# A change to a kernel

A Trainium2 kernel in raw Bass. Each change is traced through the code before it is run; then its result is given, and at the end why.

## The inputs

From the reference program:

~~~python
kernel_name = 'mk_flamingo_gated_d1_seqx_r4_26d503'
~~~

The reference program's inputs, by name, type and shape:

~~~text
x: float32 [4, 512, 512]
ctx_1024: float32 [4, 512, 256]
g_xattn: float32 [1]
g_ffn: float32 [1]
L0_xattn_in_proj_w: float32 [512, 256]
L0_xattn_conv_w: float32 [512, 4]
L0_xattn_conv_b: float32 [512]
L0_xattn_x_proj_w: float32 [48, 512]
L0_xattn_dt_proj_w: float32 [512, 16]
L0_xattn_dt_proj_b: float32 [512]
L0_xattn_A_log: float32 [512, 16]
L0_xattn_D: float32 [512]
L0_ffn_gate_weight: float32 [64, 512]
L0_ffn_inv_mapping: int32 [8, 8]
L0_ffn_mask_up_W: float32 [8, 512, 8]
L0_ffn_gate_W: float32 [8, 352, 512]
L0_ffn_gate_qa: float32 [8, 8, 8, 512]
L0_ffn_gate_qb: float32 [8, 8, 352, 8]
L0_ffn_gate_scale: float32 [8, 352]
L0_ffn_up_W: float32 [8, 352, 512]
L0_ffn_up_qa: float32 [8, 8, 8, 512]
L0_ffn_up_qb: float32 [8, 8, 352, 8]
L0_ffn_up_scale: float32 [8, 352]
L0_ffn_down_W: float32 [8, 512, 352]
L0_ffn_down_qa: float32 [8, 8, 8, 352]
L0_ffn_down_qb: float32 [8, 8, 512, 8]
L0_ffn_down_scale: float32 [8, 512]
L0_ffn_sh_gate_W: float32 [704, 512]
L0_ffn_sh_up_W: float32 [704, 512]
L0_ffn_sh_down_W: float32 [512, 704]
~~~

## The kernel

This version passes the check below. Parts that the changes do not touch are left out, as marked.

~~~python
from contextlib import ExitStack
import concourse.bass as bass
from concourse import mybir
F32 = mybir.dt.float32
F32R = mybir.dt.float32r
I32 = mybir.dt.int32
ALU = mybir.AluOpType
ACT = mybir.ActivationFunctionType
AX_X = mybir.AxisListType.X
P = 128
B, L, H = 4, 512, 512
HC = H // P
LC = L // P
DM = 256
NS, DR, TAPS = 16, 16, 4
NF, NK, NR = 8, 8, 8
# ... lines 17 to 19 left out
I = 352
IC = 3
IW = [min(P, I - P * m) for m in range(IC)]
NX = NF + 2
# ... lines 24 to 34 left out
def gated_ssm_moe(nc, x, ctxT, gu, dd, pre, rr, cst, inv, out):
    with ExitStack() as ctx:
        def sb(name, shape, dt=F32):
            return ctx.enter_context(nc.sbuf_tensor(name, shape, dt))
        def sem(name):
            return ctx.enter_context(nc.semaphore(name))
# ... lines 41 to 57 left out
        xu = sb("xu", [P, LC, H])
# ... lines 59 to 66 left out
        aw_h, aw_l = sb("aw_h", [P, L], F32R), sb("aw_l", [P, L], F32R)
        daw_s = sb("daw_s", [P, L], F32R)
        tt = sb("tt", [P, 2, L])
        hh, hl = sb("hh", [P, IC, L], F32R), sb("hl", [P, IC, L], F32R)
# ... lines 71 to 73 left out
        s_st = sb("s_st", [P, L], F32R)
        b_rep, c_rep = sb("b_rep", [P, 2, L]), sb("c_rep", [P, 2, L])
        sel = sb("sel", [P, 4, P], F32R)
        dA = sb("dA", [P, 2, L])
        wt = sb("wt", [P, 2, L])
# ... lines 79 to 94 left out
        b_q, b_g0, b_u0, b_g1, b_u1, b_d0, b_d1, b_s = [bank("b_" + n) for n in
# ... lines 96 to 100 left out
        dma_cst, dma_gu, dma_d, dma_r, dma_x, dma_ctx = (
            sem(n) for n in ("dma_cst", "dma_gu", "dma_d", "dma_r", "dma_x", "dma_ctx"))
        dma_out = sem("dma_out")
        set_dve, set_act = (
            sem(n) for n in ("set_dve", "set_act"))
        pool_scale_d, act_hi_d, dve_lo_d, pool_scale_r, act_hi_r, dve_lo_r = (
            sem(n) for n in ("pool_scale_d", "act_hi_d", "dve_lo_d", "pool_scale_r", "act_hi_r", "dve_lo_r"))
        act_hi_gu, pool_lo_g, pool_lo_u, act_mu, act_rsel = (
            sem(n) for n in ("act_hi_gu", "pool_lo_g", "pool_lo_u", "act_mu", "act_rsel"))
        dve_mu = sem("dve_mu")
        pe_qa, pe_gu, pe_wr, pe_xe, pe_dqa, pe_dn = (
            sem(n) for n in ("pe_qa", "pe_gu", "pe_wr", "pe_xe", "pe_dqa", "pe_dn"))
        pe_rep, act_ws, dve_ws, act_wrc, dve_xt, act_xe = (
            sem(n) for n in ("pe_rep", "act_ws", "dve_ws", "act_wrc", "dve_xt", "act_xe"))
        dve_xe, dve_aw, act_aw, dve_awl, act_daw, dve_daw = (
            sem(n) for n in ("dve_xe", "dve_aw", "act_aw", "dve_awl", "act_daw", "dve_daw"))
        act_tanh, dve_g2, dve_h, act_hh, dve_hl, dve_dn = (
            sem(n) for n in ("act_tanh", "dve_g2", "dve_h", "act_hh", "dve_hl", "dve_dn"))
        act_y = sem("act_y")
        dve_sel, act_rep, act_da, pool_dbu, dve_scan, dve_p = (
            sem(n) for n in ("dve_sel", "act_rep", "act_da", "pool_dbu", "dve_scan", "dve_p"))
        y_added = sem("y_added")
        act_hi_in, dve_lo_in, act_hi_x, pool_lo_x, act_d_u = (
            sem(n) for n in ("act_hi_in", "dve_lo_in", "act_hi_x", "pool_lo_x", "act_d_u"))
# ... lines 125 to 132 stand in the diff
            sem(n) for n in ("act_ln", "dve_y"))
        dve_stat, act_sqrt, dve_zh, act_tz, dve_z, dve_y3 = (
            sem(n) for n in ("dve_stat", "act_sqrt", "dve_zh", "act_tz", "dve_z", "dve_y3"))
        pe_yt, dve_x1, act_x1 = (
            sem(n) for n in ("pe_yt", "dve_x1", "act_x1"))
        dve_xn, pe_xnT, act_xnT, pe_lg = (
            sem(n) for n in ("dve_xn", "pe_xnT", "act_xnT", "pe_lg"))
        dve_rt, act_ex, pe_wdT, act_wdT, pe_fl, dve_ft = (
            sem(n) for n in ("dve_rt", "act_ex", "pe_wdT", "act_wdT", "pe_fl", "dve_ft"))
        act_fe, pe_sT, act_sr, act_sT, dve_sT = (
            sem(n) for n in ("act_fe", "pe_sT", "act_sr", "act_sT", "dve_sT"))
        def a_(b, e):
            return NX * b + e
        def r_(b, e):
            return NF * b + e
        def x_(b, e):
            return (NF + 1) * b + e
        def d_loaded(b, e):
            return 11 * b + 2 + e + (0 if isinstance(b, int) and b == B - 1 else 1)
# ... lines 152 to 158 left out
        def col(t, i, n=1):
            return t[:, bass.ds(i, n)] if not isinstance(i, int) else t[:, i:i + n]
        ROUTE_STEPS, FLAT_STEPS, STAT_STEPS = 17, 11, 17
        SETUP_DVE = 9
        ctx_h, ctx_l = [aw_h, daw_s], [aw_l, ws]
        u_h = [hh[:, 0, :], hh[:, 1, :], hh[:, 2, :], aw_h[:]]
# ... lines 165 to 171 stand in the diff
            return ((w_h, v_h), (w_h, v_l), (w_l, v_h))
        block = ctx.enter_context(nc.Block())
        @block.sync
        def _(sp):
# ... lines 176 to 184 left out
            def load_pre():
                sp.dma_start(raw_d[:, 0:PRE_ALL], pre).then_inc(dma_d, 16)
            def of_batch(t, b):
                return t[b] if isinstance(b, int) else t[bass.ds(b, 1)].rearrange("a p n -> (a p) n")
            def load_x(b):
                src = x[b] if isinstance(b, int) else x[bass.ds(b, 1)].rearrange("a l h -> (a l) h")
                sp.dma_start(xu[:], src.rearrange("(c p) h -> p c h", p=P)).then_inc(dma_x, 16)
            def load_ctx(b):
                sp.wait_ge(dve_scan, PRIME + 64 * b)
                sp.dma_start(dA[:], of_batch(ctxT, b)).then_inc(dma_ctx, 16)
            def next_d(b, e, after):
                sp.wait_ge(dve_lo_d, a_(b, e) + 1)
# ... lines 197 to 238 left out
            def batch(b, after):
                last = after is None
# ... lines 241 to 263 left out
            sp.wait_ge(dma_out, 16 * (B + 1))
        @block.tensor
        def _(pe):
            mm = nc.tensor.matmul
            def replicate(nb, e, k):
                pe.wait_ge(dve_sel, ssm_rep(nb, e, k) + 1)
                pe.wait_ge(act_rep, ssm_rep(nb, e, k) + 1)
                mm(b_s[:], sel[:, k, :], s_st[:], start=True, stop=True).then_inc(pe_rep, 1)
            def in_proj(nb):
# ... lines 273 to 277 left out
                else:
                    pe.wait_ge(dve_dn, LC * NX * (nb - 1) + 1)
# ... lines 280 to 287 left out
            def x_proj(nb):
# ... lines 289 to 300 stand in the diff
                    mm(b_dt[m][:], d_h[:, o:o + P], s_st[:], start=True, stop=False)
                    mm(b_dt[m][:], d_l[0:DR, o:o + P], s_st[0:DR, :], start=False, stop=True).then_inc(pe_dt, 1)
# ... lines 303 to 345 left out
            def wrep(r):
                pe.wait_ge(act_rsel, r + 1)
                mm(b_q[:], r_sel[:], soft_s[:], start=True, stop=True).then_inc(pe_wr, 1)
            def delta_xe(r, dn_before, h_before):
                pe.wait_ge(dve_mu, r + 1)
                pe.wait_ge(dve_ws, r + 1)
                pe.wait_ge(act_ws, r + 1)
                pe.wait_ge(dve_dn, dn_before)
                for c in range(HC):
# ... lines 355 to 361 stand in the diff
                    pe.wait_ge(dve_lo_r, r + 1)
# ... lines 363 to 371 left out
                    pe.wait_ge(dve_xe, HC * xi + HC)
# ... lines 373 to 378 stand in the diff
                        if m == 0:
                            pe.wait_ge((pool_lo_g, pool_lo_u)[j], a + 1)
                        n = 0
                        for c in range(HC):
                            cols = slice(m * P, m * P + IW[m])
# ... lines 384 to 393 stand in the diff
                        cols = slice(R_QB + m * P, R_QB + m * P + IW[m])
                        for k, (w, v) in enumerate(((r_h, aw_h), (r_h, aw_l), (r_l, aw_h))):
                            for j, out_b in ((0, bg[m]), (1, bu[m])):
# ... lines 397 to 405 stand in the diff
                        if m < IC - 1:
# ... lines 407 to 409 left out
                def adapter_a(m):
                    pe.wait_ge(dve_hl, IC * a + m + 1)
# ... lines 412 to 419 left out
                def down(tc, ms=range(IC)):
                    t = slice(tc * P, (tc + 1) * P)
                    for m in ms:
# ... lines 423 to 429 left out
                        if m == IC - 1 and not routed:
                            i.then_inc(pe_dn, 1)
                def adapter_b(tc):
                    t = slice(tc * P, (tc + 1) * P)
                    mm(bd[tc][:], daw_s[:, t], d_h[:, D_QB:D_QB + H], start=False, stop=False)
                    mm(bd[tc][:], daw_s[0:HALF, t], d_l[0:HALF, D_QB:D_QB + H],
                       start=False, stop=True).then_inc(pe_dn, 1)
                pe.wait_ge(dve_lo_d, a_(b, e) + 1)
                if routed:
# ... lines 439 to 443 left out
                    if nxt:
                        pe.wait_ge(dve_xt, HC * (r + 1) + 2)
                    down(1, range(IC - 1))
                    adapter_a(IC - 1)
# ... lines 448 to 454 stand in the diff
                    for tc in range(3):
# ... lines 456 to 461 stand in the diff
                    pe.wait_ge(dve_hl, IC * a + IC - 1)
                    down(0, range(IC - 1))
                    down(1, range(IC - 1))
                    pe.wait_ge(dve_hl, IC * a + IC)
# ... lines 466 to 468 left out
                    if start and e == NX - 1:
                        weights_transposed(b + 1)
                    down(3)
# ... lines 472 to 477 stand in the diff
                mm(four[dc][:], ident, y[:, dc, :], start=True, stop=False, skip_group_check=True)
            replicate(0, 0, 0)
            replicate(0, 0, 1)
# ... lines 481 to 494 left out
            def bridge(b, pre):
                places(b)
# ... lines 497 to 513 stand in the diff
                body(b, NF + 1, last, False, False, False, not last)
            y_transposed(0, range(LC))
            xn_transposed(0, range(HC))
            logits(0)
# ... lines 518 to 528 stand in the diff
                return nc.scalar.activation(out_, in_, func, **k)
            def rounded(out_, in_):
                return f(out_, in_, ACT.Copy)
            def split_d(loaded, routed, pe_ready, r=None):
                act.wait_ge(dma_d, 16 * loaded)
                if r is not None:
                    act.wait_ge(pool_scale_d, r + 1)
                for s_, v in pe_ready:
                    act.wait_ge(s_, v)
                n = D_SPLIT if routed else IC * H
                rounded(d_h[:, 0:n], raw_d[:, 0:n]).then_inc(act_hi_d, 1)
            def mu_conv(k, first):
                act.wait_ge(dma_r, 16 * (k + 1))
                if not first:
                    act.wait_ge(dve_daw, k)
                raw = raw_r[:, R_MU:R_MU + H]
                rounded(rnd[:], raw).then_inc(act_mu, 1)
                act.wait_ge(act_mu, 2 * k + 1)
                f(raw, raw, ACT.Copy, scale=cs[:, C_MB:C_MB + 1]).then_inc(act_mu, 1)
                if not first:
                    act.wait_ge(pe_wr, k)
                rounded(r_sel[:], raw_r[:, R_SEL:R_SEL + P]).then_inc(act_rsel, 1)
# ... lines 551 to 555 left out
            def split_gu(k, a_done, js=range(2)):
                act.wait_ge(dma_gu, 16 * (k + 1))
                if a_done is not None:
                    act.wait_ge(pe_gu, a_done)
                for j in js:
                    rounded(gu_h[:, j], raw_gu[:, j * HC * I:(j + 1) * HC * I].rearrange("p (c i) -> p c i", c=HC)
                            ).then_inc(act_hi_gu, 1)
            def rep_copy(nb, e, k):
                act.wait_ge(pe_rep, ssm_rep(nb, e, k) + 1)
                n = 16 * nb + 2 * e + k // 2
                if k % 2 == 0:
                    act.wait_ge(pool_dbu, 4 * n + 4)
                    dst = b_rep[:, k // 2, :]
                else:
                    act.wait_ge(dve_p, 4 * n + 4)
                    dst = c_rep[:, k // 2, :]
                f(dst, b_s[:], ACT.Copy).then_inc(act_rep, 1)
            def exp_tile(nb, e, j):
                t = ssm_tile(nb, e, j)
                if j == 0:
                    act.wait_ge(dve_y, nb + 1)
                act.wait_ge(dve_scan, t + 1)
                dc, k = j % 4, j // 4
                f(dA[:, j % 2, :], delta[:, dc, :], ACT.Exp,
                  scale=col(a_neg, 2 * e + (dc * NS + k))).then_inc(act_da, 1)
            def wr_copy(r):
                act.wait_ge(pe_wr, r + 1)
                act.wait_ge(dve_mu, r + 1)
                f(wr_n[:], b_q[:], ACT.Copy).then_inc(act_ws, 1)
                rounded(rnd[HALF:P, :], b_q[HALF:P, :]).then_inc(act_ws, 1)
                rounded(ws[0:HALF, :], b_q[0:HALF, :]).then_inc(act_ws, 1)
# ... lines 587 to 591 left out
            def round_ctx(nb):
                act.wait_ge(dma_ctx, 16 * (nb + 1))
                for c in range(DM // P):
                    rounded(ctx_h[c][:], dA[:, c, :]).then_inc(act_ctx, 1)
            def split_pre(nb):
# ... lines 597 to 600 left out
                else:
                    act.wait_ge(pe_dn, LC * NX * (nb - 1) + 1)
                rounded(d_h[:, 0:PRE_XP], raw_d[:, 0:PRE_XP]).then_inc(act_hi_in, 1)
                rounded(d_h[:, PRE_XP:PRE_ALL], raw_d[:, PRE_XP:PRE_ALL]).then_inc(act_hi_x, 1)
            def in_proj(nb):
                if not (isinstance(nb, int) and nb == 0):
                    act.wait_ge(dve_y3, nb)
                for m in range(HC):
                    act.wait_ge(pe_in, HC * nb + m + 1)
# ... lines 610 to 620 stand in the diff
                act.wait_ge(pe_xd, nb + 1)
                rounded(rnd[HALF:P, :], b_s[HALF:P, :]).then_inc(act_rnd, 1)
                rounded(s_st[0:HALF, :], b_s[0:HALF, :]).then_inc(act_s, 1)
                for m in range(HC):
                    act.wait_ge(pe_dt, HC * nb + m + 1)
# ... lines 626 to 637 stand in the diff
            def root(u):
# ... lines 639 to 651 left out
            def bridge(b, pre):
# ... lines 653 to 658 left out
                if pre:
                    in_proj(b + 1)
# ... lines 661 to 699 stand in the diff
                    act.wait_ge(pe_gu, IC * a + m + 1)
                    if m == 2:
                        act.wait_ge(dve_hl, IC * a + 1)
                    f(tt[0:w, m % 2, :], bg[m][0:w, :], ACT.Tanh, scale=0.5).then_inc(act_tanh, 1)
                def h_hi(m):
# ... lines 705 to 715 stand in the diff
                    xnT_copy(b + 1, (0, 1))
# ... lines 717 to 726 stand in the diff
                tanh(2)
                h_hi(2)
                if start and e == NX - 1:
# ... lines 730 to 738 left out
                if more_gu:
                    split_gu(a + 1, IC * (a + 1), (0,))
                if routed:
                    next_x(1)
# ... lines 743 to 760 stand in the diff
                if start and e == NF:
# ... lines 762 to 769 stand in the diff
            f(tgf[:], cs[:, C_GF:C_GF + 1], ACT.Tanh).then_inc(set_act, 1)
            f(pad[:, 4:5], cs[:, 0:1], ACT.Copy).then_inc(act_rep, 1)
            act.wait_ge(set_dve, SETUP_DVE)
            round_ctx(0)
# ... lines 774 to 781 stand in the diff
            rep_copy(0, 0, 0)
            rep_copy(0, 0, 1)
            def tiles_0(e, more):
                for j in range(8):
# ... lines 786 to 788 left out
                    elif j in (5, 6) and more:
                        rep_copy(0, e + 1, j - 5)
            with act.Fori(0, NF - 1) as e:
                tiles_0(e, True)
            tiles_0(NF - 1, False)
# ... lines 794 to 801 stand in the diff
                body(b, NF + 1, last, False, False, False, not last, pre)
# ... lines 803 to 806 left out
            xnT_copy(0, range(HC))
# ... lines 808 to 818 stand in the diff
            def lo(out_, raw, hi):
                return v.tensor_tensor(out_, raw, hi.bitcast(F32), ALU.subtract)
            def scale_d(b, e):
                pool.wait_ge(dma_d, 16 * d_loaded(b, e))
                v.tensor_tensor(raw_d[:, D_QB:D_QB + H], raw_d[:, D_QB:D_QB + H], raw_d[:, D_S:D_S + H],
                                ALU.mult).then_inc(pool_scale_d, 1)
            def scale_r(k):
                pool.wait_ge(dma_r, 16 * (k + 1))
                v.tensor_tensor(raw_r[:, R_QB:R_QB + I], raw_r[:, R_QB:R_QB + I], raw_r[:, R_S:R_S + I],
                                ALU.mult).then_inc(pool_scale_r, 1)
            def split_gu(k, js=range(2)):
                for j in js:
                    pool.wait_ge(act_hi_gu, 2 * k + j + 1)
                    lo(gu_l[:, j], raw_gu[:, j * HC * I:(j + 1) * HC * I].rearrange("p (c i) -> p c i", c=HC),
                       gu_h[:, j]).then_inc((pool_lo_g, pool_lo_u)[j], 1)
            def dbu(nb, e, j, ring):
                t = ssm_tile(nb, e, j)
                if j == 0:
                    pool.wait_ge(dve_y, nb + 1)
                if j % 4 == 0:
                    pool.wait_ge(act_rep, ssm_rep(nb, e, j // 2) + 2)
                pool.wait_ge(y_added, PRIME_Y + t + 1 - len(ring))
                v.tensor_tensor(ring[j % len(ring)], du[:, j % 4, :], b_rep[:, j // 4, :], ALU.mult).then_inc(pool_dbu, 1)
            def split_x_dt(nb):
# ... lines 843 to 848 stand in the diff
                    lo(ctx_l[c][:], dA[:, c, :], ctx_h[c][:]).then_inc(pool_ctx, 1)
            def add_y(nb, e, j):
                if j == 0:
                    pool.wait_ge(act_d_u, HC * (nb + 1))
# ... lines 853 to 872 stand in the diff
                    split_gu(a + 1, (1,))
                if ssm:
                    if not nxt:
                        add_y(b + 1, e, 6)
                    add_y(b + 1, e, 7)
                    if nxt:
                        dbu(b + 1, e + 1, 0, ring)
                        dbu(b + 1, e + 1, 1, ring)
            v.memset(pad[:, 5:6], 0.0).then_inc(pool_dbu, 8)
# ... lines 882 to 897 stand in the diff
                if pre:
                    split_ctx(b + 2)
# ... lines 900 to 917 stand in the diff
            tt_ = v.tensor_tensor
# ... lines 919 to 932 left out
            def selectors(nb, e, ks):
                for k in ks:
                    v.tensor_scalar(sel[:, k, :], ones[:], col(cs, 2 * e + (C_E + (k % 2) * NS + k // 2)), None,
                                    ALU.mult).then_inc(dve_sel, 1)
            def tile(nb, e, j, ring):
                t = ssm_tile(nb, e, j)
                w = ring[j % len(ring)]
                dve.wait_ge(act_da, t + 1)
                dve.wait_ge(pool_dbu, t + 9)
                v.tensor_tensor_scan(w, dA[:, j % 2, :], w, 0.0, ALU.mult, ALU.add).then_inc(dve_scan, 1)
                if j % 4 == 0:
                    dve.wait_ge(act_rep, ssm_rep(nb, e, j // 2 + 1) + 2)
                dve.wait_ge(dve_scan, t + 3)
                tt_(w, w, c_rep[:, j // 4, :], ALU.mult).then_inc(dve_p, 1)
# ... lines 947 to 969 left out
                                       ALU.mult, ALU.add)
# ... lines 971 to 978 stand in the diff
                            w = cwh[:, m * TAPS + k:m * TAPS + k + 1]
                            src = yx[:, m, k:k + L]
                            if j == 0:
                                dve.wait_ge(act_cv, HC * nb + m + 1)
                                dve.wait_ge(act_xs, HC * nb + m + 1)
# ... lines 984 to 998 stand in the diff
                lo(s_st[HALF:P, :], b_s[HALF:P, :], rnd[HALF:P, :]).then_inc(dve_s, 1)
            def one_plus(nb):
# ... lines 1001 to 1011 stand in the diff
                dve.wait_ge(act_relu, HC * (nb + 1))
                for q in range(2):
                    dve.wait_ge(dve_w, 8 * nb + 4 + q + 1)
                    tt_(delta[:, half[q], :], delta[:, half[q], :], w_e[q][:], ALU.add).then_inc(dve_w, 1)
                dve.wait_ge(dve_w, 8 * nb + 8)
                tt_(du[:], delta[:], xu[:], ALU.mult).then_inc(dve_y, 1)
            def norm_z(b):
                for c in range(LC):
                    normed(xnT, xu, c).then_inc(dve_zh, 1)
# ... lines 1021 to 1023 left out
            def y_gated(b):
# ... lines 1025 to 1027 left out
                tt_(du[:], y, xnT[:], ALU.mult).then_inc(dve_y3, 1)
            def add_ssm(b, lc):
                dve.wait_ge(pe_yt, LC * b + lc + 1)
                stt(xu[:, lc, :], bt[lc % 2][:], tgx[:], xu[:, lc, :], ALU.mult, ALU.add).then_inc(dve_x1, 1)
            def norm_x1(b):
                for c in range(LC):
                    normed(delta, xu, c).then_inc(dve_xn, 1)
# ... lines 1035 to 1075 left out
            def bridge(b, pre):
                if pre:
# ... lines 1078 to 1095 stand in the diff
                lo(r_l[:], raw_r[:, 0:R_SPLIT], r_h[:]).then_inc(dve_lo_r, 1)
# ... lines 1097 to 1099 left out
            def split_d(split_count, routed):
                dve.wait_ge(act_hi_d, split_count)
                n = D_SPLIT if routed else IC * H
                lo(d_l[:, 0:n], raw_d[:, 0:n], d_h[:, 0:n]).then_inc(dve_lo_d, 1)
# ... lines 1104 to 1117 left out
            def xe_sum(b, e, r, c):
# ... lines 1119 to 1121 left out
                tt_(xt[:, c % 2, :], bx[c][:], xnT[:, c, :], ALU.add).then_inc(dve_xt, 1)
# ... lines 1123 to 1129 stand in the diff
                    dve.wait_ge(act_wrc, r + 1)
                    tt_(aw[:], b_q[:], wr_c[:], ALU.mult).then_inc(dve_aw, 1)
                    dve.wait_ge(act_aw, r + 1)
                    lo(aw_l[:], aw[:], aw_h[:]).then_inc(dve_awl, 1)
                more_r = routed and not (last and not nxt)
# ... lines 1135 to 1137 left out
                def hidden(m):
                    w = IW[m]
                    t = tt[0:w, m % 2, :]
                    dve.wait_ge(act_tanh, IC * a + m + 1)
                    stt(t, t, 1.0, bg[m][0:w, :], ALU.add, ALU.mult).then_inc(dve_g2, 1)
                    dve.wait_ge(dve_g2, IC * a + m + 1)
                    stt(t, t, 0.5, bu[m][0:w, :], ALU.mult, ALU.mult).then_inc(dve_h, 1)
                    if m > 0 and start and e == NF:
                        add_ssm(b + 1, 2 * m - 2)
                    dve.wait_ge(act_hh, IC * a + m + 1)
                    lo(hl[0:w, m, :], t, hh[0:w, m, :]).then_inc(dve_hl, 1)
# ... lines 1149 to 1155 stand in the diff
                    dve.wait_ge(pe_dn, LC * a + tc + 2)
                    s_ = col(scal[:].rearrange("p c f -> p (c f)"), tc * NF + e) if routed else tgf[:]
                    stt(x1[:, tc, :], bd[tc][:], s_, x1[:, tc, :], ALU.mult, ALU.add).then_inc(dve_dn, 1)
# ... lines 1159 to 1170 stand in the diff
                if more_r:
                    mask_up(r + 1, False)
                tiles(2, 3)
# ... lines 1174 to 1179 stand in the diff
                    xe_sum(b, e + 1, r + 1, 1)
                hidden(2)
                if nxt:
# ... lines 1183 to 1188 left out
                if routed:
                    dve.wait_ge(pe_dqa, r + 1)
                    tt_(aw[:], b_q[:], wr_c[:], ALU.mult).then_inc(dve_aw, 1)
# ... lines 1192 to 1195 left out
                if routed:
                    dve.wait_ge(act_daw, 2 * r + 1)
                    lo(daw_s[HALF:P, :], aw[HALF:P, :], rnd[HALF:P, :]).then_inc(dve_daw, 1)
# ... lines 1199 to 1203 left out
                if start and e == NX - 1:
                    route(b + 1)
# ... lines 1206 to 1211 stand in the diff
                add_down(0)
                add_down(1)
                add_down(2)
# ... lines 1215 to 1229 left out
            v.memset(pad[:, 0:1], 0.0).then_inc(pe_dn, 1)
# ... lines 1231 to 1239 left out
            dve.wait_ge(set_act, 3)
# ... lines 1241 to 1249 stand in the diff
            selectors(0, 0, (0, 1))
            def tiles_0(e, more):
                for j in range(8):
                    tile(0, e, j, ring_0)
                    if j == 0:
                        selectors(0, e, (2, 3))
                        if more:
                            selectors(0, e + 1, (0, 1))
# ... lines 1258 to 1265 stand in the diff
                body(b, NF + 1, last, False, False, False, not last)
            dve.wait_ge(dma_x, 16)
            stats(0, xu, True)
# ... lines 1269 to 1274 left out
            stats(1, xu, False)
            norm_x1(0)
# ... lines 1277 to 1287 stand in the diff
    from concourse.bass_utils import run_bass_kernel_spmd
# ... lines 1289 to 1327 left out
    pre = np.concatenate([chunks(m["in_proj_w"].T), chunks(xp), dt], 1)
# ... lines 1329 to 1347 left out
~~~

## The check

Each version is built for the chip and then run in the instruction-level simulator with its race detector on. The run must end, and the outputs must be finite and agree with the reference within bounds. A version can fail by a data race, a semaphore race, a deadlock, NaN or inf, wrong values, a read of memory that it has not written, or a refusal by the build. The simulator fills memory that was never written with NaN and refuses most reads of bytes that still belong to an earlier tile.

## Change 1, to the kernel above

~~~diff
--- before.py
+++ after.py
@@ -125,8 +125,8 @@
         act_ctx, pool_ctx, pe_in, act_xs, dve_cv, act_tc = (
             sem(n) for n in ("act_ctx", "pool_ctx", "pe_in", "act_xs", "dve_cv", "act_tc"))
         act_cv = sem("act_cv")
-        dve_u, act_u, dve_ul, pe_xd, act_rnd, act_s = (
-            sem(n) for n in ("dve_u", "act_u", "dve_ul", "pe_xd", "act_rnd", "act_s"))
+        dve_u, act_u, pool_ul, pe_xd, act_rnd, act_s = (
+            sem(n) for n in ("dve_u", "act_u", "pool_ul", "pe_xd", "act_rnd", "act_s"))
         dve_s, pe_dt, act_abs, act_relu, act_ev, dve_w = (
             sem(n) for n in ("dve_s", "pe_dt", "act_abs", "act_relu", "act_ev", "dve_w"))
         act_ln, dve_y = (
@@ -165,7 +165,7 @@
         u_l = [hl[:, 0, :], hl[:, 1, :], hl[:, 2, :], aw_l[:]]
         w_e = [wt, tt]
         bt = [b_q, b_s]
-        b_dt = [b_g1, b_u1, b_g0, b_u0]
+        b_dt = [b_g1, b_u1, b_d0, b_d1]
         ring = [wt[:, 0, :], wt[:, 1, :]]
         ring_0 = ring + [xt[:, 0, :], xt[:, 1, :]]
         def three(w_h, w_l, v_h, v_l):
@@ -289,12 +289,13 @@
                 pe.wait_ge(pool_lo_x, nb + 1)
                 n = 0
                 for c in range(HC):
-                    pe.wait_ge(dve_ul, HC * nb + c + 1)
+                    pe.wait_ge(pool_ul, HC * nb + c + 1)
                     o = PRE_XP + c * P
                     for w, v in three(d_h[:, o:o + P], d_l[:, o:o + P], u_h[c], u_l[c]):
                         i = mm(b_s[:], w, v, start=(n == 0), stop=(n == 11))
                         n += 1
                 i.then_inc(pe_xd, 1)
+            def dt_proj(nb):
                 pe.wait_ge(dve_s, nb + 1)
                 for m in range(HC):
                     o = PRE_DT + m * P
@@ -355,7 +356,7 @@
                     if c == 2 and h_before is not None:
                         pe.wait_ge(*h_before)
                     mm(bx[c][:], mu[:, c * P:(c + 1) * P], ws[:], start=True, stop=True).then_inc(pe_xe, 1)
-            def body(b, e, last, routed, nxt, ssm, start=False):
+            def body(b, e, last, routed, nxt, ssm, start=False, proj=False):
                 a, r = a_(b, e), (r_(b, e) if routed else None)
                 xi = x_(b, e if routed else NF)
                 if routed:
@@ -373,6 +374,8 @@
                 for m in range(IC):
                     if m == 0:
                         pe.wait_ge(dve_dn, LC * a + 1)
+                    if m == 1 and proj:
+                        pe.wait_ge(act_relu, HC * (b + 1) + 2)
                     if m == 2:
                         pe.wait_ge(dve_h, IC * a + 1)
                     for j, out_b in ((0, bg[m]), (1, bu[m])):
@@ -384,10 +387,12 @@
                             for w, v in three(gu_h[:, j, c, cols], gu_l[:, j, c, cols], xe_h[:, c, :], xe_l[:, c, :]):
                                 i = mm(out_b[0:IW[m], :], w, v, start=(n == 0), stop=(n == 11 and not routed))
                                 n += 1
-                    if m < 2 and ssm:
+                        if m == 0 and proj:
+                            (x_proj, dt_proj)[j](b + 1)
+                    if proj:
+                        replicate(b + 1, e, m)
+                    elif m < 2 and ssm:
                         replicate(b + 1, e, 2 + m)
-                    if m == IC - 1 and nxt:
-                        delta_xe(r + 1, LC * a + 1, (dve_h, IC * a + 2))
                     if routed:
                         if m == 0:
                             pe.wait_ge(dve_awl, r + 1)
@@ -397,9 +402,12 @@
                                 rows = slice(j * HALF, (j + 1) * HALF)
                                 i = mm(out_b[0:IW[m], :], w[rows, cols], v[rows, :], start=False, stop=(k == 2))
                     i.then_inc(pe_gu, 1)
-                    if m == 1:
-                        if nxt:
-                            wrep(r + 1)
+                    if m == 1 and nxt:
+                        wrep(r + 1)
+                    if m == IC - 1 and proj:
+                        pe.wait_ge(act_relu, HC * (b + 2))
+                    if m == IC - 1 and nxt:
+                        delta_xe(r + 1, LC * a + 1, (dve_h, IC * a + 2))
                     if start and e == NF and m > 0:
                         y_transposed(b + 1, (2 * m - 2, 2 * m - 1))
                     if start and e == NX - 1:
@@ -448,7 +456,9 @@
                     down(0, [IC - 1])
                     down(1, [IC - 1])
                     down(2)
-                    if nxt and ssm:
+                    if proj:
+                        replicate(b + 1, e, 3)
+                    elif nxt and ssm:
                         replicate(b + 1, e + 1, 0)
                     pe.wait_ge(dve_daw, r + 2)
                     pe.wait_ge(act_daw, 2 * r + 2)
@@ -456,6 +466,8 @@
                         adapter_b(tc)
                     down(3)
                     adapter_b(3)
+                    if proj:
+                        replicate(b + 1, e + 1, 0)
                     if nxt and ssm:
                         replicate(b + 1, e + 1, 1)
                 else:
@@ -472,6 +484,7 @@
             pe.wait_ge(set_dve, SETUP_DVE)
             in_proj(0)
             x_proj(0)
+            dt_proj(0)
             pe.wait_ge(dve_y, 1)
             pe.wait_ge(act_d_u, HC)
             for dc in range(HC):
@@ -497,17 +510,11 @@
                 if pre:
                     in_proj(b + 1)
                 soft_transposed(b)
-                if pre:
-                    x_proj(b + 1)
-                    replicate(b + 1, 0, 0)
                 wrep(r_(b, 0))
-                if pre:
-                    replicate(b + 1, 0, 1)
-                delta_xe(r_(b, 0), LC * a_(b, 0) + 1, (act_relu, HC * (b + 1) + 2) if pre else None)
-                if pre:
-                    pe.wait_ge(act_relu, HC * (b + 2))
-            def batch(b, last, ssm):
-                with pe.Fori(0, NF - 1) as e:
+                delta_xe(r_(b, 0), LC * a_(b, 0) + 1, (act_cv, HC * (b + 2)) if pre else None)
+            def batch(b, last, ssm, proj):
+                body(b, 0, last, True, True, ssm, proj=proj)
+                with pe.Fori(1, NF - 1) as e:
                     body(b, e, last, True, True, ssm)
                 body(b, NF - 1, last, True, False, ssm)
                 body(b, NF, last, False, False, False, not last)
@@ -518,11 +525,11 @@
             weights_transposed(0)
             bridge(0, True)
             with pe.Fori(0, B - 2) as b:
-                batch(b, False, True)
+                batch(b, False, True, True)
                 bridge(b + 1, True)
-            batch(B - 2, False, True)
+            batch(B - 2, False, True, True)
             bridge(B - 1, False)
-            batch(B - 1, True, False)
+            batch(B - 1, True, False, False)
         @block.scalar
         def _(act):
             def f(out_, in_, func, **k):
@@ -610,11 +617,12 @@
                     f(y[:, m, :], four[m][:], ACT.Copy).then_inc(act_xs, 1)
                     f(delta[:, m, :], four[m][:], ACT.Identity, bias=cbh[:, m:m + 1],
                       scale=cwh[:, m * TAPS + TAPS - 1:m * TAPS + TAPS]).then_inc(act_cv, 1)
-            def conv_tanh(nb):
-                for m in range(HC):
+            def conv_tanh(nb, ms=range(HC)):
+                for m in ms:
                     act.wait_ge(dve_cv, 12 * nb + 6 * (m // 2) + 4 + m % 2 + 1)
                     f(du[:, m, :], delta[:, m, :], ACT.Tanh).then_inc(act_tc, 1)
-                for m in range(HC):
+            def u_hi(nb, ms=range(HC)):
+                for m in ms:
                     act.wait_ge(dve_u, HC * nb + m + 1)
                     rounded(u_h[m], xu[:, m, :]).then_inc(act_u, 1)
             def x_proj(nb):
@@ -626,12 +634,14 @@
                     bias = cs[:, C_DB + m:C_DB + m + 1]
                     f(du[:, m, :], b_dt[m][:], ACT.Abs, bias=bias).then_inc(act_abs, 1)
                     f(delta[:, m, :], b_dt[m][:], ACT.Relu, bias=bias).then_inc(act_relu, 1)
+            def exp_abs(nb):
                 act.wait_ge(act_abs, HC * (nb + 1))
                 f(du[:], du[:], ACT.Exp, scale=-1.0).then_inc(act_ev, 1)
-            def softplus(nb):
+            def log_w(nb):
                 for q in range(2):
                     act.wait_ge(dve_w, 8 * nb + q + 1)
                     f(y[:, 2 * q:2 * q + 2, :], w_e[q][:], ACT.Ln).then_inc(act_ln, 1)
+            def d_u(nb):
                 for m in range(HC):
                     act.wait_ge(dve_w, 8 * nb + 4 + m // 2 + 1)
                     f(y[:, m, :], xu[:, m, :], ACT.Copy, scale=cs[:, C_D + m:C_D + m + 1]).then_inc(act_d_u, 1)
@@ -661,39 +671,40 @@
                 act.wait_ge(pe_sT, b + 1)
                 rounded(rnd[HALF:P, :], b_s[HALF:P, :]).then_inc(act_sr, 1)
                 rounded(soft_s[0:HALF, :], b_s[0:HALF, :]).then_inc(act_sT, 1)
+                if pre:
+                    conv_tanh(b + 1, (0, 1))
+                wr_copy(r_(b, 0))
                 act.wait_ge(dma_out, 16 * (b + 1))
                 act.wait_ge(dve_x1, LC * (b + 1))
                 f(x1[:], xu[:], ACT.Copy).then_inc(act_x1, 1)
                 if pre:
-                    conv_tanh(b + 1)
-                    x_proj(b + 1)
-                    rep_copy(b + 1, 0, 0)
-                wr_copy(r_(b, 0))
-                if pre:
-                    rep_copy(b + 1, 0, 1)
+                    conv_tanh(b + 1, (2, 3))
+                    u_hi(b + 1, (0, 1))
                 xe_hi(b, 0, r_(b, 0))
                 if pre:
-                    softplus(b + 1)
-            def body(b, e, last, routed, nxt, ssm, start=False, pre=False):
+                    u_hi(b + 1, (2, 3))
+            def body(b, e, last, routed, nxt, ssm, start=False, pre=False, proj=False):
                 a, r = a_(b, e), (r_(b, e) if routed else None)
                 more_r = routed and not (last and not nxt)
                 if routed:
                     act.wait_ge(act_ws, 3 * (r + 1))
                     f(wr_c[:], wr_n[:], ACT.Copy).then_inc(act_wrc, 1)
-                if ssm:
+                inner = ssm and not proj
+                if inner:
                     exp_tile(b + 1, e, 0)
                 if routed:
                     act.wait_ge(dve_aw, 2 * r + 1)
                     rounded(aw_h[:], aw[:]).then_inc(act_aw, 1)
                 if start and routed:
                     root(2 * (b + 1))
-                if ssm:
+                if inner:
                     exp_tile(b + 1, e, 1)
-                split_d(d_loaded(b, e), routed, [(pe_dn, LC * a + 1)], r)
-                if ssm:
+                if not proj:
+                    split_d(d_loaded(b, e), routed, [(pe_dn, LC * a + 1)], r)
+                if inner:
                     exp_tile(b + 1, e, 2)
                     rep_copy(b + 1, e, 2)
-                if more_r:
+                if more_r and not proj:
                     mu_conv(r + 1, False)
                 def tanh(m):
                     w = IW[m]
@@ -705,11 +716,19 @@
                     w = IW[m]
                     act.wait_ge(dve_h, IC * a + m + 1)
                     rounded(hh[0:w, m, :], tt[0:w, m % 2, :]).then_inc(act_hh, 1)
+                if proj:
+                    x_proj(b + 1)
                 tanh(0)
+                if proj:
+                    exp_abs(b + 1)
                 h_hi(0)
+                if proj:
+                    mu_conv(r + 1, False)
+                    split_d(d_loaded(b, e), routed, [(pe_dn, LC * a + 1)], r)
+                    rep_copy(b + 1, e, 0)
                 if start and e == NX - 1 and pre:
                     round_ctx(b + 2)
-                if ssm:
+                if inner:
                     exp_tile(b + 1, e, 3)
                     rep_copy(b + 1, e, 3)
                 if start and e == NX - 1:
@@ -717,10 +736,14 @@
                 tanh(1)
                 if nxt:
                     wr_copy(r + 1)
-                if ssm:
+                if proj:
+                    log_w(b + 1)
+                if inner:
                     exp_tile(b + 1, e, 4)
                 h_hi(1)
-                if ssm:
+                if proj:
+                    rep_copy(b + 1, e, 1)
+                if inner:
                     exp_tile(b + 1, e, 5)
                 if start and e == NX - 1:
                     xnT_copy(b + 1, (2, 3))
@@ -743,18 +766,20 @@
                     next_x(2)
                 if not nxt and more_gu:
                     split_gu(a + 1, IC * (a + 1), (1,))
-                if ssm:
+                if proj:
+                    rep_copy(b + 1, e, 2)
+                if inner:
                     exp_tile(b + 1, e, 6)
                 if routed:
                     act.wait_ge(dve_aw, 2 * r + 2)
                     rounded(rnd[HALF:P, :], aw[HALF:P, :]).then_inc(act_daw, 1)
                     rounded(daw_s[0:HALF, :], aw[0:HALF, :]).then_inc(act_daw, 1)
                     next_x(3)
-                if ssm:
+                if inner:
                     exp_tile(b + 1, e, 7)
                 if nxt:
                     split_gu(a + 1, IC * (a + 1), (1,))
-                if ssm and nxt:
+                if inner and nxt:
                     rep_copy(b + 1, e + 1, 0)
                 if more_r:
                     split_r(r + 1, IC * (a + 1))
@@ -762,8 +787,15 @@
                     root(2 * (b + 1) + 1)
                 if start and routed:
                     tanh_z(b + 1)
-                if ssm and nxt:
+                if inner and nxt:
                     rep_copy(b + 1, e + 1, 1)
+                if proj:
+                    rep_copy(b + 1, e, 3)
+                    d_u(b + 1)
+                    for j in range(8):
+                        exp_tile(b + 1, e, j)
+                        if j in (4, 5):
+                            rep_copy(b + 1, e + 1, j - 4)
             act.wait_ge(dma_cst, 32)
             f(a_neg[:], cs[:, C_AL:C_AL + HC * NS], ACT.Exp).then_inc(set_act, 1)
             f(tgx[:], cs[:, C_GX:C_GX + 1], ACT.Tanh).then_inc(set_act, 1)
@@ -774,8 +806,11 @@
             split_pre(0)
             in_proj(0)
             conv_tanh(0)
+            u_hi(0)
             x_proj(0)
-            softplus(0)
+            exp_abs(0)
+            log_w(0)
+            d_u(0)
             mu_conv(0, True)
             split_r(0, None)
             split_gu(0, None)
@@ -794,8 +829,9 @@
             act.wait_ge(y_added, PRIME_Y + 64)
             for dc in range(HC):
                 f(y[:, dc, :], four[dc][:], ACT.Copy).then_inc(act_y, 1)
-            def batch(b, last, ssm, pre):
-                with act.Fori(0, NF - 1) as e:
+            def batch(b, last, ssm, pre, proj):
+                body(b, 0, last, True, True, ssm, proj=proj)
+                with act.Fori(1, NF - 1) as e:
                     body(b, e, last, True, True, ssm)
                 body(b, NF - 1, last, True, False, ssm, not last)
                 body(b, NF, last, False, False, False, not last)
@@ -808,11 +844,11 @@
             exp_scores(0)
             bridge(0, True)
             with act.Fori(0, B - 2) as b:
-                batch(b, False, True, True)
+                batch(b, False, True, True, True)
                 bridge(b + 1, True)
-            batch(B - 2, False, True, False)
+            batch(B - 2, False, True, False, True)
             bridge(B - 1, False)
-            batch(B - 1, True, False, False)
+            batch(B - 1, True, False, False, False)
         @block.gpsimd
         def _(pool):
             v = nc.gpsimd
@@ -843,6 +879,10 @@
                 pool.wait_ge(act_hi_x, nb + 1)
                 o = slice(PRE_XP, PRE_ALL)
                 lo(d_l[:, o], raw_d[:, o], d_h[:, o]).then_inc(pool_lo_x, 1)
+            def u_lo(nb):
+                for m in range(HC):
+                    pool.wait_ge(act_u, HC * nb + m + 1)
+                    v.tensor_tensor(u_l[m], xu[:, m, :], u_h[m].bitcast(F32), ALU.subtract).then_inc(pool_ul, 1)
             def split_ctx(nb):
                 for c in range(DM // P):
                     pool.wait_ge(act_ctx, 2 * nb + c + 1)
@@ -853,20 +893,29 @@
                 pool.wait_ge(dve_p, ssm_tile(nb, e, j) + 9)
                 yd = y[:, j % 4, :]
                 v.tensor_tensor(yd, yd, ring[j % 2], ALU.add).then_inc(y_added, 1)
-            def body(b, e, last, routed, nxt, ssm, start=False):
+            def first_tiles(nb):
+                dbu(nb, 0, 0, ring)
+                dbu(nb, 0, 1, ring)
+            def body(b, e, last, routed, nxt, ssm, proj=False):
                 a, r = a_(b, e), (r_(b, e) if routed else None)
                 more_r = routed and not (last and not nxt)
+                if proj:
+                    scale_r(r + 1)
+                    split_gu(a + 1)
+                    first_tiles(b + 1)
                 if ssm:
                     for j in range(6):
                         add_y(b + 1, e, j)
                         dbu(b + 1, e, j + 2, ring)
-                        if j == 2:
+                        if j == 2 and not proj:
                             scale_r(r + 1)
                 elif more_r:
                     scale_r(r + 1)
                 if nxt:
                     scale_d(b, e + 1)
-                if not (last and isinstance(e, int) and e == NX - 1):
+                if proj:
+                    add_y(b + 1, e, 6)
+                elif not (last and isinstance(e, int) and e == NX - 1):
                     split_gu(a + 1, (0,))
                     if ssm and nxt:
                         add_y(b + 1, e, 6)
@@ -882,16 +931,15 @@
             v.memset(pad[:, 6:7], 0.0).then_inc(y_added, PRIME_Y)
             split_ctx(0)
             split_x_dt(0)
+            u_lo(0)
             scale_r(0)
             split_gu(0)
             with pool.Fori(0, NF) as e:
                 for j in range(8):
                     dbu(0, e, j, ring_0)
-            def first_tiles(nb):
-                dbu(nb, 0, 0, ring)
-                dbu(nb, 0, 1, ring)
-            def batch(b, last, ssm, pre):
-                with pool.Fori(0, NF - 1) as e:
+            def batch(b, last, ssm, pre, proj):
+                body(b, 0, last, True, True, ssm, proj=proj)
+                with pool.Fori(1, NF - 1) as e:
                     body(b, e, last, True, True, ssm)
                 body(b, NF - 1, last, True, False, ssm)
                 body(b, NF, last, False, False, False)
@@ -900,18 +948,17 @@
                 body(b, NF + 1, last, False, False, False)
                 if pre:
                     split_x_dt(b + 2)
+                    u_lo(b + 2)
                 if not last:
                     scale_d(b + 1, 0)
-                if pre:
-                    first_tiles(b + 2)
             split_ctx(1)
             split_x_dt(1)
+            u_lo(1)
             scale_d(0, 0)
-            first_tiles(1)
             with pool.Fori(0, B - 2) as b:
-                batch(b, False, True, True)
-            batch(B - 2, False, True, False)
-            batch(B - 1, True, False, False)
+                batch(b, False, True, True, True)
+            batch(B - 2, False, True, False, True)
+            batch(B - 1, True, False, False, False)
         @block.vector
         def _(dve):
             v = nc.vector
@@ -971,8 +1018,8 @@
             def split_in(nb):
                 dve.wait_ge(act_hi_in, nb + 1)
                 lo(d_l[:, 0:PRE_XP], raw_d[:, 0:PRE_XP], d_h[:, 0:PRE_XP]).then_inc(dve_lo_in, 1)
-            def conv(nb):
-                for pair in range(HC // 2):
+            def conv(nb, pairs=range(HC // 2)):
+                for pair in pairs:
                     for j in range(TAPS - 1):
                         k = TAPS - 2 - j
                         for m in (2 * pair, 2 * pair + 1):
@@ -984,15 +1031,12 @@
                             else:
                                 dve.wait_ge(dve_cv, 12 * nb + 6 * pair + 2 * (j - 1) + m % 2 + 1)
                             stt(delta[:, m, :], src, w, delta[:, m, :], ALU.mult, ALU.add).then_inc(dve_cv, 1)
-            def u_parts(nb):
+            def make_u(nb, ms=range(HC)):
                 if not (isinstance(nb, int) and nb == 0):
                     dve.wait_ge(act_x1, nb)
-                for m in range(HC):
+                for m in ms:
                     dve.wait_ge(act_tc, HC * nb + m + 1)
                     stt(xu[:, m, :], du[:, m, :], 1.0, delta[:, m, :], ALU.add, ALU.mult).then_inc(dve_u, 1)
-                for m in range(HC):
-                    dve.wait_ge(act_u, HC * nb + m + 1)
-                    tt_(u_l[m], xu[:, m, :], u_h[m].bitcast(F32), ALU.subtract).then_inc(dve_ul, 1)
             def lo_state(nb):
                 dve.wait_ge(act_rnd, nb + 1)
                 dve.wait_ge(act_s, nb + 1)
@@ -1001,11 +1045,12 @@
                 dve.wait_ge(act_ev, nb + 1)
                 for q in range(2):
                     v.tensor_scalar(w_e[q][:], du[:, 2 * q:2 * q + 2, :], 1.0, None, ALU.add).then_inc(dve_w, 1)
-            def softplus(nb):
-                half = [slice(0, 2), slice(2, 4)]
+            half = [slice(0, 2), slice(2, 4)]
+            def rest_of_w(nb):
                 for q in range(2):
                     dve.wait_ge(act_ln, 2 * nb + q + 1)
                     stt(w_e[q][:], w_e[q][:], 1.0, du[:, half[q], :], ALU.subtract, ALU.subtract).then_inc(dve_w, 1)
+            def softplus(nb):
                 for q in range(2):
                     dve.wait_ge(dve_w, 8 * nb + 2 + q + 1)
                     tt_(w_e[q][:], y[:, half[q], :], w_e[q][:], ALU.subtract).then_inc(dve_w, 1)
@@ -1078,18 +1123,17 @@
                     split_in(b + 1)
                 flat_weights(b)
                 if pre:
-                    conv(b + 1)
+                    conv(b + 1, (0,))
                 lo_soft(b)
                 if pre:
-                    u_parts(b + 1)
-                    lo_state(b + 1)
-                    selectors(b + 1, 0, (0, 1))
-                    one_plus(b + 1)
+                    conv(b + 1, (1,))
                 ws_lo(r_(b, 0))
+                if pre:
+                    make_u(b + 1, (0, 1))
                 xe_sum(b, 0, r_(b, 0), 0)
                 xe(b, 0, r_(b, 0))
                 if pre:
-                    softplus(b + 1)
+                    make_u(b + 1, (2, 3))
                 dve.wait_ge(act_x1, b + 1)
             def split_r(k):
                 dve.wait_ge(act_hi_r, k + 1)
@@ -1123,7 +1167,7 @@
             def xe_lo(b, e, c):
                 dve.wait_ge(act_xe, HC * x_(b, e) + c + 1)
                 lo(xe_l[:, c, :], xt[:, c % 2, :], xe_h[:, c, :]).then_inc(dve_xe, 1)
-            def body(b, e, last, routed, nxt, ssm, start=False):
+            def body(b, e, last, routed, nxt, ssm, start=False, proj=False):
                 a, r = a_(b, e), (r_(b, e) if routed else None)
                 if routed:
                     dve.wait_ge(pe_qa, r + 1)
@@ -1149,7 +1193,7 @@
                     if m > 0 and start and e == NF:
                         add_ssm(b + 1, 2 * m - 1)
                 def tiles(*js):
-                    if ssm:
+                    if ssm and not proj:
                         for j in js:
                             tile(b + 1, e, j, ring)
                 def add_down(tc):
@@ -1159,12 +1203,17 @@
                 if start and e == NF:
                     gate_z(b + 1)
                 tiles(0)
-                if ssm:
+                if proj:
+                    lo_state(b + 1)
+                    selectors(b + 1, e, range(4))
+                elif ssm:
                     selectors(b + 1, e, (2, 3))
                     if nxt:
                         selectors(b + 1, e + 1, (0, 1))
                 tiles(1)
                 hidden(0)
+                if proj:
+                    one_plus(b + 1)
                 if start and e == NF:
                     y_gated(b + 1)
                 split_d(a_(b, e) + 1, routed)
@@ -1174,6 +1223,8 @@
                 hidden(1)
                 if nxt:
                     ws_lo(r + 1)
+                if proj:
+                    rest_of_w(b + 1)
                 tiles(4, 5)
                 if nxt:
                     xe_sum(b, e + 1, r + 1, 0)
@@ -1206,6 +1257,17 @@
                 tiles(6, 7)
                 if more_r and nxt:
                     split_r(r + 1)
+                if proj:
+                    softplus(b + 1)
+                    add_down(0)
+                    add_down(1)
+                    for j in range(8):
+                        tile(b + 1, e, j, ring)
+                        if j == 2:
+                            selectors(b + 1, e + 1, (0, 1))
+                            add_down(2)
+                            add_down(3)
+                    return
                 if start and e == NF:
                     dve.wait_ge(dve_x1, LC * (b + 2))
                     row_sums(2 * (b + 1) + 1, xu)
@@ -1241,9 +1303,10 @@
             v.tensor_scalar(a_neg[:], a_neg[:], -1.0, None, ALU.mult).then_inc(set_dve, 1)
             split_in(0)
             conv(0)
-            u_parts(0)
+            make_u(0)
             lo_state(0)
             one_plus(0)
+            rest_of_w(0)
             softplus(0)
             mask_up(0, True)
             split_r(0)
@@ -1258,8 +1321,9 @@
             with dve.Fori(0, NF - 1) as e:
                 tiles_0(e, True)
             tiles_0(NF - 1, False)
-            def batch(b, last, ssm):
-                with dve.Fori(0, NF - 1) as e:
+            def batch(b, last, ssm, proj):
+                body(b, 0, last, True, True, ssm, proj=proj)
+                with dve.Fori(1, NF - 1) as e:
                     body(b, e, last, True, True, ssm)
                 body(b, NF - 1, last, True, False, ssm, not last)
                 body(b, NF, last, False, False, False, not last)
@@ -1277,11 +1341,11 @@
             route(0)
             bridge(0, True)
             with dve.Fori(0, B - 2) as b:
-                batch(b, False, True)
+                batch(b, False, True, True)
                 bridge(b + 1, True)
-            batch(B - 2, False, True)
+            batch(B - 2, False, True, True)
             bridge(B - 1, False)
-            batch(B - 1, True, False)
+            batch(B - 1, True, False, False)
 def kernel(**inputs):
     import numpy as np
     import concourse.bacc as bacc
~~~

### Trace

1. The diff, hunk by hunk.
- Semaphores: `dve_ul` becomes `pool_ul`.
- `b_dt` changes from g1,u1,g0,u0 to g1,u1,d0,d1. The context keeps `u_l` with `aw_l[:]` last and `w_e = [wt, tt]`.
- PE: `x_proj` is split and `dt_proj` is new. Both run in `body(b, 0, proj=True)` at m=0, after gate and up respectively. `replicate` and `delta_xe` move. The bridge loses x_proj, its replicates and its waits.
- ACT: `conv_tanh`, `u_hi`, `exp_abs`, `log_w` and `d_u` are split out. In the proj body, x_proj goes before `tanh(0)`, `exp_abs` after it, `log_w` after `tanh(1)`, and `d_u` plus eight exp tiles at the end.
- Pool: `u_lo` is new. `first_tiles` moves into the body.
- DVE: `make_u` and `rest_of_w` are new. `lo_state`, `one_plus` and `softplus` move into the body, and its tiles go to the end.
- PE, ACT, Pool and DVE peel e=0 out of the Fori.

2. Names and the Pool operands. `u_lo` computes `xu[:, m, :]` minus `u_h[m].bitcast(F32)` into `u_l[m]`. These are SBUF tensors (hh, aw_h, hl, aw_l), so Pool may touch them. Its wait `act_u` >= HC*nb+m+1 follows `dve_u`, so xu and u_h are written first. The increments of `pool_ul` are 4 per batch and PE waits HC*nb+c+1, so the counts match. PE has no printed use of `dve_ul` left.

3. Are the banks of dt_proj free? For b=0, a=0, PE waits `dve_dn` >= 1. dt_proj writes g1, u1, d0 and d1. m=1 rewrites its gate and up banks only after `act_relu` >= HC*1+2 = 6, when ACT has read the first two dt tiles of batch 1 (counts 5 and 6). `delta_xe` at m=2 comes after `act_relu` >= 8, which covers the last two. The Abs read precedes each Relu on ACT's own queue. The exact bx and bd lists are left out, but these waits cover the four dt banks.

4. Could the replicate chain stick? With nb=1, rep_copy k=0 has n=16 and waits `pool_dbu` >= 68. The prime of 8 plus 64 tiles of batch 0 gives 72. k=1 waits `dve_p` >= 68, which earlier work and its prime have to supply; the prime line is left out, while 64 tiles and the readers' `+9` offset suggest 72. k=2 waits 72, which is met. The next expert's k=0 has n=18 and waits 76, four tiles into this expert; ACT issues it after exp tile 4. Pool's `first_tiles` waits `dve_y` >= 2, which softplus gives, and softplus does not wait on the Pool tiles. No cycle appears.

5. Who else owns u_h[3] and u_l[3] now? The printed line is `u_h = [hh[:, 0, :], hh[:, 1, :], hh[:, 2, :], aw_h[:]]`, and u_l ends with `aw_l[:]`. The old x_proj sat in the bridge, before the routed body. It now follows the m=0 gate matmuls. In the same proj body ACT runs `act.wait_ge(dve_aw, 2 * r + 1)` and `rounded(aw_h[:], aw[:])` before its own `x_proj(b + 1)`. DVE produces that `dve_aw` after `pe_qa` and `act_wrc`, neither of which names `pe_xd`.

6. Does pe_qa come after x_proj? The line issuing it is left out. The printed m=0 section holds gate, x_proj, up, dt_proj, replicate and then `pe.wait_ge(dve_awl, r + 1)`, with no product for b_q in between. That wait needs `dve_awl`, hence `dve_aw` and `pe_qa`, so the b_q product has to sit ahead of the loop or PE would block on itself. The increment therefore precedes x_proj on PE. ACT may overwrite aw_h while PE still has c=3 of x_proj to read, and Pool's `u_lo` may still be reading aw_h. DVE's `lo(aw_l[:], aw[:], aw_h[:])` likewise meets Pool's write and PE's read of aw_l. No printed wait orders either pair.

7. hh and hl as u parts. h_hi(0) on ACT comes after ACT's x_proj, which waits `pe_xd`; DVE writes hl[0] after lo_state, which waits `act_rnd`, itself after pe_xd. That part is ordered, which leaves the fourth pair as the exposed one.

8. Does tt survive as w_e[1]? DVE's `one_plus` after `hidden(0)` writes all of tt with 1+exp(-|x|). Writing half 0 after hidden(0) is safe against ACT's `h_hi(0)`, since `act_hh` was waited for. Half 1 is not: ACT's `tanh(1)` writes `tt[0:w, 1, :]` after `pe_gu` >= IC*a+2, and PE's m=1 needs only `act_relu`. ACT's intervening exp_abs, mu_conv, split_d and rep_copy name no `dve_w`. Thus one_plus and tanh(1) write tt half 1 from two engines with no wait between them.

9. The later reads. ACT order is `tanh(1)`, `wr_copy`, `log_w(b + 1)`. log_w takes Ln of `w_e[1]` = tt, after tanh(1) and possibly hidden(1) have replaced half 1. DVE then writes all of tt in `rest_of_w`, and ACT's `tanh(2)` writes half 0 after waiting only `dve_hl` >= IC*a+1, which precedes rest_of_w. `softplus` reads tt only after hidden(2). So even a lucky interleaving leaves wrong logarithm inputs, with Ln of a negative value possible.

10. Other places. The Trainium skill's architecture overview states that engines run in parallel and synchronize only through semaphores, so ACT's and DVE's queues give no help here. wt as w_e[0] is free: ring tiles wait for `dve_y`. The set-up path runs u_hi, exp_abs, log_w and d_u in the old order with no tanh between, so batch 0 stays sound.

11. Weighing. The first proj body, b=0 and e=0, holds unordered accesses to aw_h and aw_l across ACT, DVE, Pool and PE, and then to tt between DVE and ACT. These exist on every schedule, and a race detector should meet them before wrong numbers or NaN from Ln reach an output. The forecast is a data race, with bad values as the consequence.

Verdict before the run: it fails with a data race (chance of passing: 4 in 100).

### Result

The version failed with a data race.

~~~text
RaceCondition: Single-core race (core 0)
WRITE(aw_h) without proper synchronization with prior op READ(aw_h) which is Pool instruction #88, but this WRITE is only synchronized with Pool instructions through #83.
Prior Instruction I-5609 :  PL TensorTensor wait:S[act_u]>=8 out=[dt.float32r@aw_l_set:[[512, 128], [1, 512]]] in=[dt.float32@xu_set+1536:[[2048, 128], [1, 512]], dt.float32@aw_h_set:[[512, 128], [1, 512]]] op=AluOpType.subtract  update:S[pool_ul]++1
Current Instruction I-3924 : ACT Activation wait:S[dve_aw]>=R[Activation_tmp_3921] out=[dt.float32r@aw_h_set:[[512, 128], [1, 512]]] in=[dt.float32@aw_set:[[512, 128], [1, 512]], 0, 1, 0] func=ActivationFunctionType.Copy  update:S[act_aw]++1
~~~

## Trying a fix

Steps 5 and 6 found this: Pool #88, I-5609, is `u_lo` for m=3, waiting `act_u` >= 8 and reading `aw_h`; ACT's I-3924 overwrites it, synchronized only through #83. Both parts of pair 3 need other homes, as does `tt`, step 8's second slip.

~~~diff
--- before.py
+++ after.py
@@ -162,7 +162,7 @@
         SETUP_DVE = 9
         ctx_h, ctx_l = [aw_h, daw_s], [aw_l, ws]
-        u_h = [hh[:, 0, :], hh[:, 1, :], hh[:, 2, :], aw_h[:]]
-        u_l = [hl[:, 0, :], hl[:, 1, :], hl[:, 2, :], aw_l[:]]
-        w_e = [wt, tt]
+        u_h = [hh[:, 0, :], hh[:, 1, :], hh[:, 2, :], daw_s[:]]
+        u_l = [hl[:, 0, :], hl[:, 1, :], hl[:, 2, :], ws[:]]
+        w_e = [wt, dA]
         bt = [b_q, b_s]
         b_dt = [b_g1, b_u1, b_d0, b_d1]
~~~

`daw_s` is next written after ACT has waited for `pe_xd`. `ws` is read by the bridge's `delta_xe` before the last `make_u`, and rewritten by `wr_copy(r + 1)` after `pe_xd`. `dA` rests between `split_ctx` and the exp tiles, which wait for `dve_y`. No space or count is added. The risk is a left-out use of these tensors, or a later fault in the moved tiles and banks; passing is more likely than not. Chance of passing: 77 in 100.

The patched version passed the check.

The run confirms that with `daw_s`, `ws` and `dA` in these roles no race is left that the check finds; it was not run on a chip. The patch cures the `aw_h` fault, adds no wait and gives up no part of the change. The `aw_l` and `tt` hunks were not tested alone. That `delta_xe` has read `ws` before Pool writes it rests on the left-out wait in `xe_sum`, a guess at those lines.

## Why change 1 failed

The deciding rule is the message's: a write must be ordered after the prior read. A semaphore orders a reader on another engine only if its count reaches the writer, directly or through a third engine.

Before the change, ACT's `x_proj(b + 1)` stood in the bridge. Its `pe_xd` wait, and with it PE's wait for the subtractions, came ahead of the body's write to `aw_h`. The softplus steps likewise ended in the bridge, before any `tanh` of the body.

A chip would be exposed too: the Trainium skill's architecture overview calls unsynchronized access to the same memory a real hazard (no chip run).

The trace in hindsight. The forecast was right. Steps 5 and 6 decided it. Step 9 is false twice. "even a lucky interleaving leaves wrong logarithm inputs": if `one_plus` lands after `tanh(1)` and `log_w` reads before `hidden(1)`, the inputs are right and `hidden(1)` gets wrong data instead. "waiting only `dve_hl` >= IC*a+1": `tanh(2)` also waits `pe_gu` >= IC*a+3, though that does not cover `rest_of_w`. Step 8's "PE's m=1 needs only `act_relu`" is also false: `replicate(b + 1, e, m)` waits for `dve_sel` and `act_rep` before that `pe_gu` increment, though neither covers `one_plus`. Step 3 rested on left-out bank lists, step 4 on the unprinted `dve_p` prime, and step 6 inferred the unprinted b_q product. The result settles the `aw_h` pair; the `aw_l` and `tt` races were not run by themselves, and the patched version has neither.

To carry over. When a stage moves from a bridge into a body that runs other work, list every buffer it borrows under an alias, and check that each writer in that body is ordered, directly or through other engines, after the stage's last use of the buffer, including a use moved to another engine, or else that the stage's accesses are ordered after the body's last use.
